# A change to a kernel

A Trainium2 kernel in raw Bass. Each change is traced through the code before it is run; then its result is given, and at the end why.

## The inputs

From the reference program:

~~~python
kernel_name = 'mk_flamingo_gated_d1_seqx_r2_c4f081'
~~~

The reference program's inputs, by name, type and shape:

~~~text
x: float32 [8, 100, 1024]
ctx_512: float32 [8, 722, 256]
g_xattn: float32 [1]
g_ffn: float32 [1]
L0_xattn_Wq: float32 [1024, 1024]
L0_xattn_Wkv_expand: float32 [2048, 256]
L0_xattn_Wout: float32 [1024, 1024]
L0_ffn_w1: float32 [4096, 1024]
L0_ffn_w2: float32 [1024, 4096]
~~~

## The kernel

This version passes the check below. Parts that the changes do not touch are left out, as marked.

~~~python
from contextlib import ExitStack
import concourse.bass as bass
from concourse import mybir
F32 = mybir.dt.float32
BF16 = mybir.dt.bfloat16
F8 = mybir.dt.float8e4
F16 = mybir.dt.float16
I16 = mybir.dt.int16
I32 = mybir.dt.int32
ALU = mybir.AluOpType
ACT = mybir.ActivationFunctionType
AX = mybir.AxisListType
P = 128
B, S, H = 8, 100, 1024
L = 256
HD = 64
F = 4096
N = B * S
HALF = N // 2
HB = B // 2
KC = H // P
LC = L // P
FC = F // P
LN_EPS = 1e-5
Q_EPS = 1e-5
Q_MAX = 127.0
BIG = 3.0e38
TINY = 1e-30
EXPONENT = 0x7F800000
TOP = 2.0 ** 14
XN_SCALE = 2.0 ** 10
NSTAGE = 4
NTILE = FC
NWI = 5
NJOB = 2 * KC
NGROUP = 4 * KC
TT = -(-N // P)
REST = N - (TT - 1) * P
NG = P // REST
NPAIR = 4
HW = FC * P // NPAIR
LAST_PAIR = NPAIR * (TT - 1)
WORK = 4 * H
CUT = 3 * P
SIDE = [slice(0, CUT), slice(CUT, N)]
WIDE = N - CUT
def flamingo_layer(nc, x_tok, x_t, ctx_t, wq, wkv, wv, wout, w1, w2, g_attn, g_ffn, out_t):
    with ExitStack() as ctx:
        def sb(name, shape, dt):
            return ctx.enter_context(nc.sbuf_tensor(name, shape, dt))
        def sem(name):
            return ctx.enter_context(nc.semaphore(name))
        def sems(names):
            return [sem(name) for name in names.split()]
        region_x = sb("region_x", [P, KC * N], F32)
# ... lines 56 to 66 left out
        region_w2 = sb("region_w2", [P, B * H], F32)
# ... lines 68 to 82 left out
        NSM = 4
# ... lines 84 to 87 left out
        NY = 4
# ... lines 89 to 92 left out
        stage = sb("stage", [P, NSTAGE, H], F32)
        region_i = sb("region_i", [P, NWI * H], I16)
        wint = region_i[:].rearrange("p (r m) -> p r m", r=NWI)
        hint = wint[:, 2:4]
        region_d = sb("region_d", [P, 2 * P + H // 2], F32)
        diag = region_d[:, 0:2 * P].rearrange("p (r m) -> p r m", r=2)
        hb = [region_c[:, c * H // 2:(c + 1) * H // 2].bitcast(BF16) for c in range(3)]\
            + [region_d[:, 2 * P:].bitcast(BF16)]
        peaks = region_d[:, 0:2 * P].rearrange("p (r m) -> p r m", r=2)
        peaks_b = region_d[:, 0:P // 2].bitcast(BF16)
        ones_b = region_d[:, 2 * P:2 * P + P // 2].bitcast(BF16)
        ident = sb("ident", [P, P], F32)
        ident_b = sb("ident_b", [P, P], BF16)
        ones = sb("ones", [P, P], F32)
        region_m = sb("region_m", [P, HB * S // 2], F32)
        mask = region_m[0:S, :].bitcast(BF16).rearrange("p (b k) -> p b k", b=HB)
        bn2 = sb("bn2", [P, B, 2, 6], F32)
        mv2 = sb("mv2", [P, B, 2], F32)
        bn, mv = bn2[0:S], mv2[0:S]
# ... lines 112 to 128 left out
        wg = sb("wg", [P, NJOB + 2], F32)
        ws = sb("ws", [P, NJOB + 1], F32)
        wi = sb("wi", [P, NJOB + 1], F32)
        pair = [ctx.enter_context(nc.psum_tensor(f"pair{i}", [P, 1024], F32)) for i in range(2)]
        bank = [p[:, i * 512:(i + 1) * 512] for p in pair for i in range(2)]
        bank += [ctx.enter_context(nc.psum_tensor(f"bank{i}", [P, 512], F32))[:, 0:512] for i in range(4, 8)]
# ... lines 135 to 138 left out
        y_out = [sem(f"y_out{r}") for r in range(NY)]
        wq_in = [sem(f"wq_in{r}") for r in range(2)]
        wkv_in = [sem(f"wkv_in{r}") for r in range(2)]
        wout_in = [sem(f"wout_in{r}") for r in range(3)]
        stage_in = [sem(f"stage_in{r}") for r in range(NSTAGE)]
        consts_made, dve_own, pool_own, act_own, gate_done = sems("consts_made dve_own pool_own act_own gate_done")
        ln1_act, ln1_var, ln1_sd, ln1_ready, x_normed = sems("ln1_act ln1_var ln1_sd ln1_ready x_normed")
        x_normed_pool, tr1_done, xn_hi, xn_lo = sems("x_normed_pool tr1_done xn_hi xn_lo")
        wv_in, v_ws, peaks_made, peak_found, ws_done = sems("wv_in v_ws peaks_made peak_found ws_done")
        w_hi, w_lo = sems("w_hi w_lo")
        proj_done, qk_out, v_out, scores_done, min_done = sems("proj_done qk_out v_out scores_done min_done")
        exp_done, rcp_done, normed, p_turned, pT_out, pv_done = sems("exp_done rcp_done normed p_turned pT_out pv_done")
        attn_out, attn_lo = sems("attn_out attn_lo")
        abs_done, mag_done, sums_done, tot_done, scale_done, w_int = sems("abs_done mag_done sums_done tot_done scale_done w_int")
        w_quant, w_sign = sems("w_quant w_sign")
        o_done, x2_out, x2_turned, mean_done, xc_done = sems("o_done x2_out x2_turned mean_done xc_done")
        ln2_var, ln2_root, k_done, xi_done, xb_done = sems("ln2_var ln2_root k_done xi_done xb_done")
        turned, turn_out, d_done, d6_in, same_made = sems("turned turn_out d_done d6_in same_made")
        hq_in = [sem(f"hq_in{c}") for c in range(NPAIR)]
        f1_done, h_done, parts_made, parts_in, s_done = sems("f1_done h_done parts_made parts_in s_done")
        h_int, hb_dve, hb_act, e_diag, e_done, e_out = sems("h_int hb_dve hb_act e_diag e_done e_out")
        f2_done, y_scaled, y_added = sems("f2_done y_scaled y_added")
        MEAN_SLOT = 14
        SUM_W1 = (0, "S", 0)
        MAX_V = (NJOB, "M", 0)
        job_slot = {4 * (c - 2): c for c in range(2, KC)} | {9 + 2 * o: KC + o for o in range(KC)}
        slot_units = {-2: [(0, "K", 0), (0, "K", 1), (0, "V", 0), (0, "V", 1), (1, "K", 0), (1, "K", 1),
                           (1, "V", 0), (1, "V", 1), (0, "M", 0)],
                      -1: [(0, "Q", 0), (1, "M", 0), (0, "Q", 1)]}
        for c in range(1, KC):
            s = 4 * (c - 1)
            slot_units[s] = [(c, "K", 0), (c, "K", 1)] if c > 1 else []
            slot_units[s + 1] = [(c, "Q", 0)]
            slot_units[s + 2] = [(c, "Q", 1)]
            slot_units[s + 3] = [(c, "V", 0), (c, "V", 1)] if c > 1 else []
        slot_units[MEAN_SLOT].append(SUM_W1)
        slot_units[4 * (KC - 1)] = slot_units.pop(4 * (KC - 1) - 2)
        slot_units[4 * (KC - 1) - 2] = slot_units.pop(4 * (KC - 1) - 3)
        slot_units[3] = [MAX_V] + slot_units[3]
        for s, job in job_slot.items():
            units = slot_units.get(s + 1, [])
            lead = [u for u in units[:1] if u[1] == "K"]
            slot_units[s + 1] = lead + [(job, "M", 0)] + units[len(lead):]
        part_of_q = {}
        for c in range(1, KC):
            s = 4 * (c - 1)
            part_of_q[s, (c, "Q", 0)] = range(2)
            if c < KC - 1:
                part_of_q[s + 1, (c, "Q", 0)] = range(2, KC)
                part_of_q[s + 1, (c, "Q", 1)] = range(1)
                part_of_q[s + 2, (c, "Q", 1)] = range(1, KC)
            else:
                part_of_q[s + 1, (c, "Q", 0)] = range(2, 5)
                part_of_q[s + 2, (c, "Q", 0)] = range(5, KC)
        unit_order = [u for s in sorted(slot_units) for u in slot_units[s]]
        NUMBER = {u: n for n, u in enumerate(unit_order)}
        begun = []
        for s in sorted(slot_units):
            begun += [u for u in slot_units[s] if u not in begun]
            begun += [u for (at, u), ks in part_of_q.items() if at == s and u not in begun]
        BANK = {u: n % 3 for n, u in enumerate(begun)}
        LAST_IN = dict(zip(begun[3:], begun))
        reader = {"K": qk_out, "Q": qk_out, "V": v_out, "S": scale_done, "M": peak_found}
        COPIED = {u: sum(reader[v[1]] is reader[u[1]] for v in unit_order[:n + 1]) for n, u in enumerate(unit_order)}
        HEAD_START = {29: (0, KC - 2), 30: (1, KC - 1), 31: (2, KC - 1)}
        def unit_copied(e, unit):
            e.wait_ge(reader[unit[1]], COPIED[unit])
        def projected(e, unit):
            e.wait_ge(proj_done, NUMBER[unit] + 1)
        ORDER = [0, 1] + [job_slot[t] for t in sorted(job_slot)]
        AT = {job: n for n, job in enumerate(ORDER)}
        EVEN = S // 16 * 16
        SUMMED = [0, 2, 4]
        OWN = [slice(1, HB, 2), slice(HB + 1, B)]
        NSUMMED = [2, 3]
        def x_loaded(e, b):
            e.wait_ge(x_in[b], 16)
            e.wait_ge(x_rest_in[b // HB], 16)
        def job_data(job):
            if job < KC:
                return wq_raw[:, job % 2], wq_p[:, job % 2], wq_in[job % 2], 16 * (job // 2 + 1)
            o = job - KC
            return wout_raw[:, o % 3], wout_p[:, :, o], wout_in[o % 3], 16 * (o // 3 + 1)
        NT = 4 * NTILE
        FIRST_ROUND = MEAN_SLOT + 1
        FFN_SLOT = 47
        def slot_of(n):
            p, k = divmod(n, NTILE)
            if p == 2:
                return 28 + k // 2 if k < 4 else 26 + k if k < 8 else 34 + (k - 8) * 10 // 24
            if p == 3:
                return FFN_SLOT - 2 + k // 2 if k < NSTAGE else FFN_SLOT + (k - NSTAGE) * 24 // 28
            return (2 * k // 5, FIRST_ROUND + 2 * k // 5)[p]
        LOADS = (0, NTILE, 2 * NTILE - NSTAGE, 3 * NTILE - NSTAGE)
        def load_of(n):
            p, k = divmod(n, NTILE)
            return LOADS[p] + k - (NSTAGE if p % 2 else 0)
        def tile_of(k):
            return (k - NSTAGE) % NTILE
# ... lines 238 to 240 left out
        LAST_SLOT = slot_of(NT - 1)
        def tiles_rounded(s):
            return [n // (2 * NTILE) * NTILE + n % NTILE for n in tiles_of.get(s, []) if n // NTILE % 2]
        def stage_tile(n):
            return stage[:, load_of(n) % NSTAGE, :]
        def stage_wait(e, n):
            e.wait_ge(stage_in[load_of(n) % NSTAGE], 16 * (load_of(n) // NSTAGE + 1))
        def abs_by_dve(t):
            return t % 2 == 1 and slot_of(t // NTILE * NTILE + t) < NGROUP
        def measured(e, t):
            e.wait_ge(mag_done if abs_by_dve(t) else abs_done, sum(abs_by_dve(v) == abs_by_dve(t) for v in range(t + 1)))
        def stage_free(e, n):
            load = load_of(n) - NSTAGE
            if load < 0:
                return
            w, i = divmod(load, 2 * NTILE - NSTAGE)
            if i < NTILE - NSTAGE:
                measured(e, w * NTILE + i)
            else:
                e.wait_ge(w_int, w * NTILE + i - (NTILE - NSTAGE) + 1)
        def by_dve(t):
            return t % 2 == 0
        def quantised(e, t):
            e.wait_ge(w_quant if by_dve(t) else w_sign, sum(by_dve(v) == by_dve(t) for v in range(t + 1)))
        def quantised_to(e, last):
            quantised(e, last)
            quantised(e, max(t for t in range(last) if by_dve(t) != by_dve(last)))
        def all_quantised(e, w):
            quantised_to(e, NTILE * (w + 1) - 1)
        def int_slot(t):
            return t % 4 if t < NTILE else (0, 1, 4)[t % 3]
        def quantised_tile(t):
            w, k = divmod(t, NTILE)
            i = tile_of(k)
            return w1_q[:, i] if w == 0 else w2_q[:, i // 4, i % 4 * KC:(i % 4 + 1) * KC]
        AT_OUTPUT_PE = {8: [("x2", 0)], 9: [("x2", 1)], 10: [("x2", 2)], 12: [("xq", 0)], 13: [("xq", 1)],
                        14: [("xq", 2)]}
        AT_OUTPUT_DVE = {8: [("stats", 0)], 9: [("stats", 1), ("absmax", 0)],
# ... lines 279 to 281 left out
        AT_OUTPUT_ACT = {38: [("centre", 0)], 39: [("centre", 1)], 40: [("round", 0), ("centre", 2)],
                         41: [("round", 1)], 42: [("round", 2), ("xq", 0)], 43: [("xq", 1), ("xq", 2)]}
        TURN_X2 = {4 * n - 11: n for n in range(3, TT)}
        TURN_XQ = {4 * n - 6: n for n in range(3, TT)}
        SPREAD_E = {0: (0, 1), 1: (2,), 2: (3,), 3: (4,), 4: (5,), 5: (6,)}
        USE = {("xq", n): n for n in range(TT)}
        TURN_H = {FFN_SLOT + 4 * t + 8: t for t in range(TT)}
        def hq_parts(t):
            if t == TT - 1:
                return [(slice(g * REST, (g + 1) * REST), g, slice(WIDE - REST, WIDE)) for g in range(NG)]
            a = t * P - SIDE[t // 3].start
            return [(slice(0, P), 0, slice(a, a + P))]
        def h_moved(e, t, c):
            e.wait_ge(hq_in[c], 16 * sum(len(hq_parts(v)) for v in range(t + 1) if c < chunks(v)))
        def turn_bank(*use):
            return bank[6 + USE[use] % 2].bitcast(BF16)
        def turn_read(e, *use):
            e.wait_ge(turn_out, USE[use] + 1)
        def was_turned(e, *use):
            e.wait_ge(turned, USE[use] + 1)
        def tokens(n):
            return min(P, N - n * P)
        def ln2_rows(n):
            a = 0 if n < 3 else 1
            return xc_rows[a][:, n % 2], xi_rows[a][:, n % 2], xb_rows[a][:, n % 2]
        def turned_to_sign(i):
            return tiles_rounded(FFN_SLOT + i - 3) if i else []
        LATE = [t for s in range(FFN_SLOT + LAST_PAIR - 2, LAST_SLOT + 1) for t in tiles_rounded(s)]
        def out_bank(u):
            return bank[u % 4]
        def chunks(t):
            return NPAIR if t < TT - 1 else 1
        def by_act(c):
            return c % 2 == 1
        def hb_made(e, t, c):
            e.wait_ge(hb_act if by_act(c) else hb_dve, 2 * t + c // 2 + 1)
        block = ctx.enter_context(nc.Block())
        @block.sync
        def _(sp):
            def load_wq(c):
                if c >= 2:
                    sp.wait_ge(w_lo, AT[c - 2] + 1)
                sp.dma_start(wq_raw[:, c % 2], wq[c]).then_inc(wq_in[c % 2], 16)
            def load_wkv(c):
                if c >= 2:
                    projected(sp, (c - 2, "V", 1))
                sp.dma_start(wkv_sb[:, c % 2], wkv[c]).then_inc(wkv_in[c % 2], 16)
            def load_wout(o):
                if o >= 3:
                    sp.wait_ge(w_lo, AT[KC + o - 3] + 1)
                sp.dma_start(wout_raw[:, o % 3], wout[o]).then_inc(wout_in[o % 3], 16)
            def load_x(half):
                bs = slice(half * HB, (half + 1) * HB)
                sp.dma_start(x_rows[EVEN:S, bs, :], x_tok[bs, EVEN:S, :].rearrange("b t f -> t b f"))\
                    .then_inc(x_rest_in[half], 16)
                for b in range(half * HB, (half + 1) * HB):
                    sp.dma_start(x_rows[0:EVEN, b, :], x_tok[b, 0:EVEN, :]).then_inc(x_in[b], 16)
            def load_tile(n):
                p, k = divmod(n, NTILE)
                if p % 2 and k < NSTAGE:
                    return
                stage_free(sp, n)
                sp.dma_start(stage_tile(n), (w1, w2)[p // 2][tile_of(k) if p % 2 else k])\
                    .then_inc(stage_in[load_of(n) % NSTAGE], 16)
            def turn_h(t):
                was_turned(sp, "xq", 2 if t < 3 else TT - 1)
                for c in range(chunks(t)):
                    hb_made(sp, t, c)
                    for rows, g, where in hq_parts(t):
                        blocks = slice((c + g) * KC, (c + g + 1) * KC)
                        sp.dma_start_transpose(hq[t > 2][:, blocks, where], hb[c][rows, :]).then_inc(hq_in[c], 16)
# ... lines 353 to 400 left out
        def _(pool):
            pool.memset(ident[:], 0.0).then_inc(pool_own, 1)
            pool.memset(ident_b[:], 0.0).then_inc(pool_own, 1)
            pool.memset(mask, 0.0).then_inc(pool_own, 1)
            pool.memset(minus_half[:], -0.5).then_inc(pool_own, 1)
            pool.memset(ones_b, 1.0).then_inc(pool_own, 1)
            pool.memset(ones[:], 1.0).then_inc(consts_made, 1)
            pool.wait_ge(pool_own, 5)
# ... lines 409 to 427 left out
            def inverse_root(n):
                pool.wait_ge(ln2_var, n + 1)
                w = tokens(n)
                nc.gpsimd.tensor_tensor(row[0:w, 2, n:n + 1], row[0:w, 0, n:n + 1], minus_half[0:w, 0:1], ALU.pow)\
                    .then_inc(ln2_root, 1)
            def round_h(t):
                pool.wait_ge(s_done, t + 1)
                for c in range(chunks(t)):
                    if t == 0 and c == 0:
                        all_quantised(pool, 0)
                    if c % 2 == 0 and 2 * t + c // 2:
                        pool.wait_ge(hb_dve, 2 * t + c // 2)
                    if c % 2 == 1 and 2 * t + c // 2:
                        pool.wait_ge(hb_act, 2 * t + c // 2)
                    nc.gpsimd.tensor_scalar(hint[:, c % 2], h_rows[:, t % 2, c, :], row[:, 8, t:t + 1], 0.0,
                                            ALU.mult, ALU.add).then_inc(h_int, 1)
            def ln1_norm(half):
                pool.wait_ge(ln1_ready, half + 1)
                for b in range(half * HB + 1, (half + 1) * HB, 2):
                    nc.gpsimd.tensor_scalar(x_rows[:, b, :], x_rows[:, b, :], tiny[:, 2, b:b + 1], tiny[:, 6, b:b + 1],
                                            ALU.mult, ALU.add).then_inc(x_normed_pool, 1)
# ... lines 449 to 469 left out
        def _(act):
            def root(dst, src):
                return nc.scalar.activation(dst, src, ACT.Sqrt)
# ... lines 473 to 484 left out
            def ln1_root(half):
                act.wait_ge(ln1_var, half + 1)
                root(tiny[:, 1, half * HB:(half + 1) * HB], tiny[:, 0, half * HB:(half + 1) * HB]).then_inc(ln1_sd, 1)
            def copy_xn(m):
                half, c = divmod(m, KC)
                act.wait_ge(tr1_done, m + 1)
                nc.scalar.copy(xn_T[:, 0, c, half * HALF:(half + 1) * HALF], bank[3 + m % 5][:, 0:HALF])\
                    .then_inc(xn_hi, 1)
            def split_hi(job):
                raw, pair, _, _ = job_data(job)
                act.wait_ge(ws_done, AT[job] + 1)
                if 2 <= job < KC:
                    projected(act, (job - 2, "Q", 1))
                nc.scalar.activation(pair[:, 0], raw, ACT.Copy, scale=ws[:, job:job + 1]).then_inc(w_hi, 1)
            def copy_unit(c, kind, half):
                projected(act, (c, kind, half))
                if c >= 2:
                    act.wait_ge(scores_done, 4 * (c - 1))
                src = bank[BANK[c, kind, half]][:, 0:HALF]
                t = slice(half * HALF, (half + 1) * HALF)
                if kind == "K":
                    nc.scalar.copy(k_T[:, c % 2, t], src).then_inc(qk_out, 1)
                else:
                    nc.scalar.activation(q_T[:, c % 2, t], src, ACT.Copy, scale=wi[:, c:c + 1]).then_inc(qk_out, 1)
            def copy_v(c, half):
                projected(act, (c, "V", half))
                nc.scalar.copy(v_rows[:, c % 2, half * HB:(half + 1) * HB, :],
                               bank[BANK[c, "V", half]][0:S, :].rearrange("p (b f) -> p b f", b=HB))\
                    .then_inc(v_out, 1)
            def sign_tile(t):
                act.wait_ge(w_int, t + 1)
                nc.scalar.activation(quantised_tile(t), wint[:, int_slot(t), :].rearrange("p (k m) -> p k m", k=KC),
                                     ACT.Sign, saturate=False).then_inc(w_sign, 1)
            def abs_tile(n):
                p, i = divmod(n, NTILE)
                stage_wait(act, n)
                if n == 2 * NTILE:
                    all_quantised(act, 0)
                t = p // 2 * NTILE + i
                before = [v for v in range(t) if not abs_by_dve(v)]
                if before:
                    measured(act, before[-1])
                nc.scalar.activation(wint[:, 0, :].bitcast(BF16), stage_tile(n), ACT.Abs, accum_out=wsum[:, p // 2, i:i + 1]).then_inc(abs_done, 1)
# ... lines 528 to 552 left out
            for s in range(NGROUP + 3):
# ... lines 554 to 570 left out
                if 2 <= s < NGROUP + 2:
# ... lines 572 to 574 left out
                        act.wait_ge(pv_done, g - 1)
                    nc.scalar.copy(pT[:, g % 2, :], bank[5 + g % 2][0:S, 0:HALF]).then_inc(pT_out, 1)
                if 4 <= s < NGROUP + 3 and s % 2 == 0:
                    q = (s - 4) // 2
                    act.wait_ge(pv_done, 2 * q + 2)
                    if q == 0:
                        act.wait_ge(v_ws, 1)
                    nc.scalar.activation(attn_T[:, 0, q // 2, (q % 2) * HALF:(q % 2 + 1) * HALF], bank[7][:, 0:HALF],
                                         ACT.Copy, scale=ws[:, NJOB:NJOB + 1]).then_inc(attn_out, 1)
                if s - 2 in job_slot:
                    split_hi(job_slot[s - 2])
                for n in tiles_of.get(s, []):
                    if n // NTILE % 2 == 0 and not abs_by_dve(n // (2 * NTILE) * NTILE + n % NTILE):
                        abs_tile(n)
            def centre(n):
                act.wait_ge(mean_done, n + 1)
                if n == 0:
                    act.wait_ge(pv_done, NGROUP)
                if n == 3:
                    act.wait_ge(o_done, 2 * KC)
# ... lines 595 to 602 left out
            def round_x(n):
                act.wait_ge(k_done, n + 1)
                if n >= 2:
                    act.wait_ge(xb_done, n - 1)
                w = tokens(n)
                xc, xi, _ = ln2_rows(n)
                nc.scalar.activation(xi[0:w], xc[0:w], ACT.Copy, scale=row[0:w, 5, n:n + 1]).then_inc(xi_done, 1)
            def copy_xq(n):
                was_turned(act, "xq", n)
                w = tokens(n)
                src = turn_bank("xq", n).rearrange("p (c t) -> p c t", c=KC)[:, :, 0:w]
                nc.scalar.copy(xq_T[:, :, n * P:n * P + w], src).then_inc(turn_out, 1)
# ... lines 615 to 626 left out
            def cast_h(t, c):
                act.wait_ge(h_int, NPAIR * t + c + 1)
                if t:
                    h_moved(act, t - 1, c)
                nc.scalar.copy(hb[c], hint[:, c % 2]).then_inc(hb_act, 1)
            def copy_e(r):
                act.wait_ge(e_done, (3, TT)[r])
                if r == 0:
                    act.wait_ge(f1_done, LAST_PAIR + 1)
                    nc.scalar.copy(e_bc[:, 0:CUT], bank[4][:, 0:CUT]).then_inc(e_out, 1)
                else:
                    nc.scalar.copy(e_bc[:, CUT:N], bank[5][:, 0:WIDE]).then_inc(e_out, 1)
# ... lines 639 to 665 left out
        def _(dve):
            count = [0]
            def link(ins):
                count[0] += 1
                ins.then_inc(dve_own, 1)
                dve.wait_ge(dve_own, count[0])
            def inv_root(hs):
                ve, r, t = (tiny[:, i, hs] for i in (0, 2, 3))
                link(nc.vector.tensor_tensor(t, r, r, ALU.mult))
                link(nc.vector.tensor_tensor(t, t, ve, ALU.mult))
                link(nc.vector.tensor_scalar(t, t, -0.5, 1.5, ALU.mult, ALU.add))
                link(nc.vector.tensor_tensor(r, r, t, ALU.mult))
            def power_below(v):
                link(nc.vector.tensor_scalar(v, v, TINY, None, ALU.max))
                link(nc.vector.tensor_scalar(v.bitcast(I32), v.bitcast(I32), EXPONENT, None, ALU.bitwise_and))
            def largest(job):
                raw, _, arrived, value = job_data(job)
                dve.wait_ge(arrived, value)
                v = wm[:, job:job + 1]
                link(nc.vector.tensor_reduce(v, raw, AX.X, ALU.max, apply_absolute_value=True))
                power_below(v)
                nc.vector.tensor_scalar(peaks_b, ident_b[:], v, 1.0 / TOP, ALU.mult, ALU.mult).then_inc(peaks_made, 1)
            def find_peak(unit, first, count):
                projected(dve, unit)
                src = bank[BANK[unit]][:, 0:count * P].rearrange("p (r m) -> p r m", r=count)
                nc.vector.tensor_reduce(wg[:, first:first + count], src, AX.X, ALU.max).then_inc(peak_found, 1)
                unit_copied(dve, unit)
            def scale(job):
                find_peak((job, "M", 0), job, 1)
                g = wg[:, job:job + 1]
                back = wi[:, NJOB:NJOB + 1]
                if job == KC:
                    dve.wait_ge(gate_done, 1)
                    link(nc.vector.tensor_scalar(back, back, gt[:, 0:1], None, ALU.mult))
                nc.vector.tensor_scalar(wi[:, job:job + 1], g, -HD ** -0.5 / XN_SCALE if job < KC else back, None,
                                        ALU.mult)
                nc.vector.reciprocal(ws[:, job:job + 1], g).then_inc(ws_done, 1)
            def split_lo(job):
                raw, pair, _, _ = job_data(job)
                dve.wait_ge(w_hi, AT[job] + 1)
                nc.vector.scalar_tensor_tensor(pair[:, 1], raw, ws[:, job:job + 1], pair[:, 0],
                                               ALU.mult, ALU.subtract).then_inc(w_lo, 1)
            def ctx_magnitude():
                dve.wait_ge(ctx_in, 16)
                link(nc.vector.tensor_reduce(wm[:, NJOB:NJOB + 1], region_c[:], AX.X, ALU.max,
                                             apply_absolute_value=True))
            def v_magnitudes():
                dve.wait_ge(wv_in, 16)
                link(nc.vector.tensor_reduce(wm[:, NJOB + 1:NJOB + 2], wv_all, AX.X, ALU.max,
                                             apply_absolute_value=True))
                for r in range(2):
                    last = nc.vector.tensor_scalar(peaks[:, r, :], ident[:], wm[:, NJOB + r:NJOB + r + 1], None,
                                                   ALU.mult)
                last.then_inc(peaks_made, 1)
            def attn_scale():
                find_peak(MAX_V, NJOB, 2)
                g = wg[:, NJOB:NJOB + 1]
                link(nc.vector.scalar_tensor_tensor(g, g, float(L), wg[:, NJOB + 1:NJOB + 2], ALU.mult, ALU.mult))
                power_below(g)
                link(nc.vector.reciprocal(ws[:, NJOB:NJOB + 1], g))
                nc.vector.tensor_scalar(wi[:, NJOB:NJOB + 1], g, 1.0 / TOP, None, ALU.mult)
                nc.vector.tensor_scalar(ws[:, NJOB:NJOB + 1], ws[:, NJOB:NJOB + 1], TOP, None, ALU.mult)\
                    .then_inc(v_ws, 1)
            def ln1_stats(b):
                x_loaded(dve, b)
                for t in range(2):
                    last = nc.vector.bn_stats(bn[:, b, t, :], x_rows[:, b, t * 512:(t + 1) * 512])
                link(last)
                link(nc.vector.bn_aggr(mv[:, b, :], bn[:, b, :, :]))
# ... lines 735 to 751 left out
            def xn_low(m):
                half, c = divmod(m, KC)
                t = slice(half * HALF, (half + 1) * HALF)
                dve.wait_ge(xn_hi, m + 1)
                nc.vector.tensor_tensor(xn_T[:, 1, c, t], bank[3 + m % 5][:, 0:HALF], xn_T[:, 0, c, t], ALU.subtract)\
                    .then_inc(xn_lo, 1)
            def copy_v(c, half):
                projected(dve, (c, "V", half))
                if c >= 2:
                    dve.wait_ge(pv_done, 4 * (c - 1))
                nc.vector.tensor_copy(v_rows[:, c % 2, half * HB:(half + 1) * HB, :],
                                      bank[BANK[c, "V", half]][0:S, :].rearrange("p (b f) -> p b f", b=HB))\
                    .then_inc(v_out, 1)
            def clip_tile(t):
                dve.wait_ge(w_int, t + 1)
                nc.vector.tensor_scalar(quantised_tile(t), wint[:, int_slot(t), :].rearrange("p (k m) -> p k m", k=KC),
                                        1.0, -1.0, ALU.min, ALU.max, saturate=False).then_inc(w_quant, 1)
            def sum_tile(n):
                p, i = divmod(n, NTILE)
                stage_wait(dve, n)
                nc.vector.tensor_reduce(wsum[:, p // 2, i:i + 1], stage_tile(n), AX.X, ALU.add,
                                        apply_absolute_value=True).then_inc(mag_done, 1)
            def sum_columns(w):
                tiles = range(NTILE * w, NTILE * (w + 1))
                measured(dve, max(t for t in tiles if abs_by_dve(t)))
                measured(dve, max(t for t in tiles if not abs_by_dve(t)))
                nc.vector.tensor_reduce(wtot[:, w, 0:1], wsum[:, w, :], AX.X, ALU.add).then_inc(sums_done, 1)
            def finish_scale(w):
                if w == 0:
                    projected(dve, SUM_W1)
                else:
                    dve.wait_ge(tot_done, 1)
                src = bank[BANK[SUM_W1] if w == 0 else 5]
                link(nc.vector.tensor_scalar(wtot[:, w, 1:2], src[:, 0:1], 1.0 / (F * H), Q_EPS,
                                             ALU.mult, ALU.max))
                link(nc.vector.reciprocal(wtot[:, w, 2:3], wtot[:, w, 1:2]))
                nc.vector.tensor_scalar(wtot[:, w, 3:4], wtot[:, w, 1:2], 1.0 / Q_MAX, None, ALU.mult)\
                    .then_inc(scale_done, 1)
# ... lines 790 to 808 left out
            def attn_low(q):
                dve.wait_ge(attn_out, q + 1)
                c, t = q // 2, slice(q % 2 * HALF, (q % 2 + 1) * HALF)
                nc.vector.scalar_tensor_tensor(attn_T[:, 1, c, t], bank[7][:, 0:HALF], ws[:, NJOB:NJOB + 1],
                                               attn_T[:, 0, c, t], ALU.mult, ALU.subtract).then_inc(attn_lo, 1)
            def invert_sums(g):
                dve.wait_ge(exp_done, g + 1)
                if g >= 2:
                    dve.wait_ge(normed, g - 1)
                nc.vector.reciprocal(srcp[:, g % 2, :], ssum[:, g % 2, :]).then_inc(rcp_done, 1)
            for s in range(NGROUP):
                if s:
                    invert_sums(s - 1)
                for g in (s, s + 1) if s % 2 == 0 else ():
                    dve.wait_ge(scores_done, g + 1)
                    nc.vector.tensor_reduce(least[:, g % 2, :],
                                            bank[3 + g % 2][0:S, 0:HALF].rearrange("p (b k) -> p b k", b=HB),
                                            AX.X, ALU.min).then_inc(min_done, 1)
                for t in tiles_rounded(s - 1):
                    if by_dve(t):
                        clip_tile(t)
                if s >= 5 and s % 2 == 1:
                    attn_low((s - 5) // 2)
                if s == MEAN_SLOT + 1:
                    finish_scale(0)
                for c, kind, half in slot_units.get(s, []):
                    if kind == "V":
                        copy_v(c, half)
                if s == 3:
                    attn_scale()
                if s - 1 in job_slot:
                    scale(job_slot[s - 1])
                if s in job_slot:
                    largest(job_slot[s])
                if s == 2:
                    v_magnitudes()
                if s - 3 in job_slot:
                    split_lo(job_slot[s - 3])
                for n in tiles_of.get(s, []):
                    if n // NTILE % 2 == 0 and abs_by_dve(n // (2 * NTILE) * NTILE + n % NTILE):
                        sum_tile(n)
                if s == MEAN_SLOT - 1:
                    sum_columns(0)
            invert_sums(NGROUP - 1)
            def gated_add(u):
                half, o = divmod(u, KC)
                dve.wait_ge(o_done, u + 1)
                if u < KC and u % 2 == 0:
                    dve.wait_ge(xT_in[u // 2], 16)
                x2 = x2_T[:, o, half * HALF:(half + 1) * HALF]
                nc.vector.scalar_tensor_tensor(x2, out_bank(u)[:, 0:HALF], wi[:, KC + o:KC + o + 1], x2,
                                               ALU.mult, ALU.add)\
                    .then_inc(x2_out, 1)
            def ln2_stats(n):
                dve.wait_ge(x2_turned, n + 1)
                w = tokens(n)
                for i in range(2):
                    last = nc.vector.bn_stats(bn2[0:w, n % 2, i, :], bank[4 + i][0:w, :])
                link(last)
                link(nc.vector.bn_aggr(mv2[0:w, n, :], bn2[0:w, n % 2, :, :]))
                nc.vector.tensor_scalar(row[0:w, 7, n:n + 1], mv2[0:w, n, 0:1], -1.0, None, ALU.mult)\
                    .then_inc(mean_done, 1)
                nc.vector.tensor_scalar(row[0:w, 0, n:n + 1], mv2[0:w, n, 1:2], LN_EPS, None, ALU.add)\
                    .then_inc(ln2_var, 1)
            def ln2_absmax(n):
                dve.wait_ge(xc_done, n + 1)
                w = tokens(n)
                link(nc.vector.tensor_reduce(row[0:w, 4, n:n + 1], ln2_rows(n)[0][0:w], AX.X, ALU.max,
                                             apply_absolute_value=True))
            def ln2_scales(n):
                dve.wait_ge(ln2_root, n + 1)
                w = tokens(n)
                ve, r, t, am, kk, d = (row[0:w, i, n:n + 1] for i in (0, 2, 3, 4, 5, 6))
                link(nc.vector.tensor_scalar(t, r, r, ve, ALU.mult, ALU.mult))
                link(nc.vector.tensor_scalar(t, t, -0.5, 1.5, ALU.mult, ALU.add))
                link(nc.vector.tensor_scalar(r, r, t, None, ALU.mult))
                link(nc.vector.tensor_scalar(am, am, r, Q_EPS, ALU.mult, ALU.max))
                link(nc.vector.reciprocal(t, am))
                nc.vector.tensor_scalar(kk, t, Q_MAX, r, ALU.mult, ALU.mult).then_inc(k_done, 1)
                nc.vector.tensor_scalar(d, am, wtot[0:w, 0, 3:4], None, ALU.mult).then_inc(d_done, 1)
            def cast_x(n):
                dve.wait_ge(xi_done, n + 1)
                if n >= 2:
                    was_turned(dve, "xq", n - 2)
                w = tokens(n)
                _, xi, xb = ln2_rows(n)
                nc.vector.tensor_copy(xb[0:w], xi[0:w]).then_inc(xb_done, 1)
# ... lines 896 to 906 left out
            def largest_h(i):
                t, c = divmod(i, NPAIR)
                dve.wait_ge(h_done, i + 1)
                last = nc.vector.tensor_reduce(h_part[:, t % 2, c:c + 1], h_rows[:, t % 2, c, :], AX.X, ALU.max,
                                               apply_absolute_value=True)
                link(last)
            def h_scales(t, am):
                link(nc.vector.tensor_scalar(am, am, Q_EPS, None, ALU.max))
                s, e = (row[:, i, t:t + 1] for i in (8, 9))
                link(nc.vector.reciprocal(s, am))
                nc.vector.tensor_scalar(s, s, Q_MAX, None, ALU.mult).then_inc(s_done, 1)
                link(nc.vector.tensor_scalar(e, am, wtot[:, 1, 3:4], gt[:, 1:2], ALU.mult, ALU.mult))
            def tile_scales(t):
                am = row[:, 4, t:t + 1]
                link(nc.vector.tensor_reduce(am, h_part[:, t % 2, :], AX.X, ALU.max))
                h_scales(t, am)
            def spread_parts():
                t = TT - 1
                nc.vector.tensor_scalar(in_group[:], groups[:], h_part[:, t % 2, 0:1], None, ALU.mult)\
                    .then_inc(parts_made, 1)
            def rest_scales():
                t = TT - 1
                dve.wait_ge(parts_in, 1)
                am = row[:, 4, t:t + 1]
                link(nc.vector.tensor_reduce(am, bank[1][:, 0:NG], AX.X, ALU.max))
                h_scales(t, am)
            def cast_h(t, c):
                dve.wait_ge(h_int, NPAIR * t + c + 1)
                if t:
                    h_moved(dve, t - 1, c)
                nc.vector.tensor_copy(hb[c], hint[:, c % 2]).then_inc(hb_dve, 1)
            def diag_e(t):
                if t >= 2:
                    dve.wait_ge(e_done, t - 1)
                w = tokens(t)
                nc.vector.tensor_scalar(diag[0:w, t % 2, 0:w], ident[0:w, 0:w], row[0:w, 9, t:t + 1], None, ALU.mult)\
                    .then_inc(e_diag, 1)
# ... lines 944 to 994 left out
        def _(pe):
            def turn_x(m):
# ... lines 997 to 1006 left out
                last.then_inc(tr1_done, 1)
            def split_product(out, w, x, ks, first, final):
                for k in ks:
                    wk = [w[:, p, k * P:(k + 1) * P] for p in range(2)]
                    xk = [x[:, p, k] for p in range(2)]
                    for n, (a, b) in enumerate(((0, 0), (0, 1), (1, 0))):
                        last = nc.tensor.matmul(out, wk[a], xk[b], start=(k == first and n == 0),
                                                stop=(k == final and n == 2))
                return last
            def project(c, kind, half, ks=range(KC)):
                out = bank[BANK[c, kind, half]]
                if (c, kind, half) in LAST_IN and 0 in ks:
                    unit_copied(pe, LAST_IN[c, kind, half])
                w = wkv_sb[:, c % 2]
                t = slice(half * HALF, (half + 1) * HALF)
                if kind in "KV":
                    pe.wait_ge(wkv_in[c % 2], 16 * (c // 2 + 1))
                    if c == 0:
                        pe.wait_ge(ctx_in, 16)
                if kind == "S":
                    last = total(0)
                elif kind == "M":
                    pe.wait_ge(peaks_made, COPIED[c, kind, half])
                    if c == NJOB:
                        last = nc.tensor.matmul(out[:, 0:2 * P], ones[:], region_d[:, 0:2 * P],
                                                start=True, stop=True)
                    else:
                        last = nc.tensor.matmul(out[:, 0:P], ones_b, peaks_b, start=True, stop=True)
                elif kind == "K":
                    for k in range(LC):
                        last = nc.tensor.matmul(out[:, 0:HALF], w[:, k, :], ctx_sb[:, k, t],
                                                start=(k == 0), stop=(k == LC - 1))
                elif kind == "V":
                    for b in range(HB):
                        n = half * HB + b
                        for k in range(LC):
                            last = nc.tensor.matmul(out[0:S, b * P:(b + 1) * P],
                                                    ctx_sb[:, k, n * S:(n + 1) * S], w[:, LC + k, :],
                                                    start=(k == 0), stop=(k == LC - 1))
                else:
                    pe.wait_ge(w_lo, AT[c] + 1)
                    if c == 0:
                        pe.wait_ge(xn_lo, KC * (half + 1))
                    last = split_product(out[:, 0:HALF], wq_p[:, c % 2], xn_T[:, :, :, t], ks, 0, KC - 1)
                if KC - 1 in ks:
                    last.then_inc(proj_done, 1)
            def scores(q):
                c, half = divmod(q, 2)
                unit_copied(pe, (c, "Q", half))
                unit_copied(pe, (c, "K", half))
                if q == 0:
                    pe.wait_ge(xn_lo, 2 * KC)
                else:
                    pe.wait_ge(exp_done, 2 * q)
                for h in range(2):
                    nc.tensor.matmul(bank[3 + h][0:S, 0:HALF], ident_b[0:S, 0:S],
                                     mask.rearrange("p b k -> p (b k)"), start=True, stop=False)
                for b in range(HB):
                    t = slice((half * HB + b) * S, (half * HB + b + 1) * S)
                    for h in range(2):
                        rows = slice(HD * h, HD * (h + 1))
                        last = nc.tensor.matmul(bank[3 + h][0:S, b * S:(b + 1) * S], q_T[rows, c % 2, t],
                                                k_T[rows, c % 2, t], start=False, stop=(b == HB - 1))
                        if b == HB - 1:
                            last.then_inc(scores_done, 1)
            def turn_p(g):
                pe.wait_ge(normed, g + 1)
                if g >= 2:
                    pe.wait_ge(pT_out, g - 1)
                for b in range(HB):
                    last = nc.tensor.transpose(bank[5 + g % 2][0:S, b * S:(b + 1) * S], sm[:, g % NSM, b, :],
                                               ident[0:S, 0:S])
                last.then_inc(p_turned, 1)
# ... lines 1080 to 1091 left out
            def total(w):
                pe.wait_ge(sums_done, w + 1)
                out = bank[BANK[SUM_W1] if w == 0 else 5]
                return nc.tensor.matmul(out[:, 0:1], ones[:], wtot[:, w, 0:1], start=True, stop=True)
            def out_proj(u, ks=range(KC)):
                half, o = divmod(u, KC)
                if 0 in ks:
                    pe.wait_ge(w_lo, NJOB)
                    if u < 3:
                        pe.wait_ge(v_out, 2 * KC)
# ... lines 1102 to 1104 left out
                    else:
                        pe.wait_ge(x2_out, u - 3)
                pe.wait_ge(attn_lo, 2 * ks[-1] + 1 + half)
                last = split_product(out_bank(u)[:, 0:HALF], wout_p[:, :, o],
                                     attn_T[:, :, :, half * HALF:(half + 1) * HALF], ks, 0, KC - 1)
# ... lines 1110 to 1126 left out
            def turn_free(*use):
                n = USE[use]
                if n == 0:
                    pe.wait_ge(pT_out, NGROUP)
                elif n == 1:
                    pe.wait_ge(attn_lo, 2 * KC)
                else:
                    pe.wait_ge(turn_out, n - 1)
            def turn_xq(n):
                pe.wait_ge(xb_done, n + 1)
                turn_free("xq", n)
                w = tokens(n)
                out = turn_bank("xq", n)
                for c in range(KC):
                    last = nc.tensor.transpose(out[:, c * P:c * P + w], ln2_rows(n)[2][0:w, c * P:(c + 1) * P],
                                               ident_b[0:w, 0:w])
                last.then_inc(turned, 1)
# ... lines 1144 to 1164 left out
            def spread_e(t):
                pe.wait_ge(e_diag, t + 1)
                if t == 0:
                    pe.wait_ge(xc_done, TT)
                    pe.wait_ge(mean_done, TT)
                w = tokens(t)
                nc.tensor.matmul(bank[4 + (t > 2)][:, t * P - SIDE[t > 2].start:t * P - SIDE[t > 2].start + w], ones[0:w, :], diag[0:w, t % 2, 0:w],
                                 start=True, stop=True).then_inc(e_done, 1)
            def gather_parts():
                pe.wait_ge(same_made, 1)
                pe.wait_ge(parts_made, 1)
                pe.wait_ge(h_done, LAST_PAIR + 1)
                nc.tensor.matmul(bank[1][:, 0:NG], same.rearrange("p g t -> p (g t)"), in_group[:],
                                 start=True, stop=True).then_inc(parts_in, 1)
            def output(u):
                half, o = divmod(u, KC)
# ... lines 1181 to 1200 left out
            for n in range(4):
                project(0, "Q", 0, range(n, n + 1))
                turn_x(KC + 4 + n)
            project(0, "Q", 0, range(4, KC))
            project(0, "Q", 1, range(4))
            project(1, "M", 0)
            project(0, "Q", 1, range(4, KC))
            for s in range(NGROUP + 3):
                if s < NGROUP and s % 2 == 0:
                    scores(s // 2)
                held = []
                for unit in slot_units.get(s, []):
                    ks = part_of_q.get((s, unit), range(KC))
                    if unit[1] == "M" and unit is not slot_units[s][-1] \
                            and slot_units[s][slot_units[s].index(unit) + 1][1] == "Q":
                        held.append(unit)
                    elif held:
                        project(*unit, ks[:2])
                        project(*held.pop())
                        project(*unit, ks[2:])
                    else:
                        project(*unit, ks)
                for (at, unit), ks in part_of_q.items():
                    if at == s and KC - 1 not in ks:
                        project(*unit, ks)
                if s in HEAD_START:
                    out_proj(HEAD_START[s][0], range(HEAD_START[s][1]))
                if 2 <= s < NGROUP + 2:
                    turn_p(s - 2)
                if s == NGROUP + 2:
                    out_proj(4)
                if s >= 4 and s % 2 == 0:
                    weigh_v(s // 2 - 2)
                if s == NGROUP + 1:
# ... lines 1235 to 1259 left out
def kernel(x, ctx_512, g_xattn, g_ffn, L0_xattn_Wq, L0_xattn_Wkv_expand, L0_xattn_Wout, L0_ffn_w1, L0_ffn_w2):
# ... lines 1261 to 1263 left out
    def a(v):
        return np.asarray(v)
    x, ctxs = a(x), a(ctx_512)
    def tiles(w):
        o, i = w.shape
        return w.reshape(o // P, P, i // P, P).transpose(0, 3, 2, 1)
# ... lines 1270 to 1287 left out
    aps = [nc.dram_tensor(k, v.shape, mybir.dt.from_np(v.dtype), kind="ExternalInput").ap() for k, v in arrays.items()]
    out = nc.dram_tensor("out_t", (KC, P, N), F32, kind="ExternalOutput").ap()
# ... lines 1290 to 1294 left out
~~~

## The check

Each version is built for the chip and then run in the instruction-level simulator with its race detector on. The run must end, and the outputs must be finite and agree with the reference within bounds. A version can fail by a data race, a semaphore race, a deadlock, NaN or inf, wrong values, a read of memory that it has not written, or a refusal by the build. The simulator fills memory that was never written with NaN and refuses most reads of bytes that still belong to an earlier tile.

## Change 1, to the kernel above

~~~diff
--- before.py
+++ after.py
@@ -99,7 +99,7 @@
         hb = [region_c[:, c * H // 2:(c + 1) * H // 2].bitcast(BF16) for c in range(3)]\
             + [region_d[:, 2 * P:].bitcast(BF16)]
         peaks = region_d[:, 0:2 * P].rearrange("p (r m) -> p r m", r=2)
-        peaks_b = region_d[:, 0:P // 2].bitcast(BF16)
+        peaks_b = region_d[:, 0:3 * P // 2].bitcast(BF16).rearrange("p (r m) -> p r m", r=3)
         ones_b = region_d[:, 2 * P:2 * P + P // 2].bitcast(BF16)
         ident = sb("ident", [P, P], F32)
         ident_b = sb("ident_b", [P, P], BF16)
@@ -145,7 +145,7 @@
         ln1_act, ln1_var, ln1_sd, ln1_ready, x_normed = sems("ln1_act ln1_var ln1_sd ln1_ready x_normed")
         x_normed_pool, tr1_done, xn_hi, xn_lo = sems("x_normed_pool tr1_done xn_hi xn_lo")
         wv_in, v_ws, peaks_made, peak_found, ws_done = sems("wv_in v_ws peaks_made peak_found ws_done")
-        w_hi, w_lo = sems("w_hi w_lo")
+        w_hi, w_lo, diag_made = sems("w_hi w_lo diag_made")
         proj_done, qk_out, v_out, scores_done, min_done = sems("proj_done qk_out v_out scores_done min_done")
         exp_done, rcp_done, normed, p_turned, pT_out, pv_done = sems("exp_done rcp_done normed p_turned pT_out pv_done")
         attn_out, attn_lo = sems("attn_out attn_lo")
@@ -175,10 +175,9 @@
         slot_units[4 * (KC - 1)] = slot_units.pop(4 * (KC - 1) - 2)
         slot_units[4 * (KC - 1) - 2] = slot_units.pop(4 * (KC - 1) - 3)
         slot_units[3] = [MAX_V] + slot_units[3]
+        peaks_at = {}
         for s, job in job_slot.items():
-            units = slot_units.get(s + 1, [])
-            lead = [u for u in units[:1] if u[1] == "K"]
-            slot_units[s + 1] = lead + [(job, "M", 0)] + units[len(lead):]
+            peaks_at.setdefault(s + (2 if job < KC else 3), []).append(job)
         part_of_q = {}
         for c in range(1, KC):
             s = 4 * (c - 1)
@@ -214,6 +213,10 @@
         def x_loaded(e, b):
             e.wait_ge(x_in[b], 16)
             e.wait_ge(x_rest_in[b // HB], 16)
+        def peak_diag(job):
+            return peaks_b[:, 0 if job < KC else 1 + job % 2]
+        def peak_out(job):
+            return bank[3 + job // KC][:, 512 - P // 2:]
         def job_data(job):
             if job < KC:
                 return wq_raw[:, job % 2], wq_p[:, job % 2], wq_in[job % 2], 16 * (job // 2 + 1)
@@ -581,8 +584,8 @@
                         act.wait_ge(v_ws, 1)
                     nc.scalar.activation(attn_T[:, 0, q // 2, (q % 2) * HALF:(q % 2 + 1) * HALF], bank[7][:, 0:HALF],
                                          ACT.Copy, scale=ws[:, NJOB:NJOB + 1]).then_inc(attn_out, 1)
-                if s - 2 in job_slot:
-                    split_hi(job_slot[s - 2])
+                for job in peaks_at.get(s, []):
+                    split_hi(job)
                 for n in tiles_of.get(s, []):
                     if n // NTILE % 2 == 0 and not abs_by_dve(n // (2 * NTILE) * NTILE + n % NTILE):
                         abs_tile(n)
@@ -684,15 +687,22 @@
                 v = wm[:, job:job + 1]
                 link(nc.vector.tensor_reduce(v, raw, AX.X, ALU.max, apply_absolute_value=True))
                 power_below(v)
-                nc.vector.tensor_scalar(peaks_b, ident_b[:], v, 1.0 / TOP, ALU.mult, ALU.mult).then_inc(peaks_made, 1)
+                nc.vector.tensor_scalar(peak_diag(job), ident_b[:], v, 1.0 / TOP, ALU.mult, ALU.mult)\
+                    .then_inc(peaks_made if job < 2 else diag_made, 1)
             def find_peak(unit, first, count):
                 projected(dve, unit)
                 src = bank[BANK[unit]][:, 0:count * P].rearrange("p (r m) -> p r m", r=count)
                 nc.vector.tensor_reduce(wg[:, first:first + count], src, AX.X, ALU.max).then_inc(peak_found, 1)
                 unit_copied(dve, unit)
+            def peak(job, s):
+                dve.wait_ge(scores_done, s + 1 + job // KC)
+                link(nc.vector.tensor_reduce(wg[:, job:job + 1], peak_out(job), AX.X, ALU.max))
             def scale(job):
-                find_peak((job, "M", 0), job, 1)
                 g = wg[:, job:job + 1]
+                if job < 2:
+                    find_peak((job, "M", 0), job, 1)
+                else:
+                    link(nc.vector.tensor_scalar(g.bitcast(I32), g.bitcast(I32), EXPONENT, None, ALU.bitwise_and))
                 back = wi[:, NJOB:NJOB + 1]
                 if job == KC:
                     dve.wait_ge(gate_done, 1)
@@ -819,6 +829,8 @@
             for s in range(NGROUP):
                 if s:
                     invert_sums(s - 1)
+                for job in peaks_at.get(s, []):
+                    peak(job, s)
                 for g in (s, s + 1) if s % 2 == 0 else ():
                     dve.wait_ge(scores_done, g + 1)
                     nc.vector.tensor_reduce(least[:, g % 2, :],
@@ -836,14 +848,14 @@
                         copy_v(c, half)
                 if s == 3:
                     attn_scale()
-                if s - 1 in job_slot:
-                    scale(job_slot[s - 1])
+                for job in peaks_at.get(s, []):
+                    scale(job)
                 if s in job_slot:
                     largest(job_slot[s])
                 if s == 2:
                     v_magnitudes()
-                if s - 3 in job_slot:
-                    split_lo(job_slot[s - 3])
+                for job in peaks_at.get(s - 1, []):
+                    split_lo(job)
                 for n in tiles_of.get(s, []):
                     if n // NTILE % 2 == 0 and abs_by_dve(n // (2 * NTILE) * NTILE + n % NTILE):
                         sum_tile(n)
@@ -1031,7 +1043,7 @@
                         last = nc.tensor.matmul(out[:, 0:2 * P], ones[:], region_d[:, 0:2 * P],
                                                 start=True, stop=True)
                     else:
-                        last = nc.tensor.matmul(out[:, 0:P], ones_b, peaks_b, start=True, stop=True)
+                        last = nc.tensor.matmul(out[:, 0:P], ones_b, peak_diag(c), start=True, stop=True)
                 elif kind == "K":
                     for k in range(LC):
                         last = nc.tensor.matmul(out[:, 0:HALF], w[:, k, :], ctx_sb[:, k, t],
@@ -1058,6 +1070,11 @@
                     pe.wait_ge(xn_lo, 2 * KC)
                 else:
                     pe.wait_ge(exp_done, 2 * q)
+                for job in peaks_at.get(2 * q, []):
+                    pe.wait_ge(diag_made, AT[job] - 1)
+                    for i in range(2):
+                        nc.tensor.matmul(peak_out(job), ones_b, peak_diag(job)[:, i * P // 2:(i + 1) * P // 2],
+                                         start=(i == 0), stop=(i == 1))
                 for h in range(2):
                     nc.tensor.matmul(bank[3 + h][0:S, 0:HALF], ident_b[0:S, 0:S],
                                      mask.rearrange("p b k -> p (b k)"), start=True, stop=False)
@@ -1208,18 +1225,8 @@
             for s in range(NGROUP + 3):
                 if s < NGROUP and s % 2 == 0:
                     scores(s // 2)
-                held = []
                 for unit in slot_units.get(s, []):
-                    ks = part_of_q.get((s, unit), range(KC))
-                    if unit[1] == "M" and unit is not slot_units[s][-1] \
-                            and slot_units[s][slot_units[s].index(unit) + 1][1] == "Q":
-                        held.append(unit)
-                    elif held:
-                        project(*unit, ks[:2])
-                        project(*held.pop())
-                        project(*unit, ks[2:])
-                    else:
-                        project(*unit, ks)
+                    project(*unit, part_of_q.get((s, unit), range(KC)))
                 for (at, unit), ks in part_of_q.items():
                     if at == s and KC - 1 not in ks:
                         project(*unit, ks)
~~~

### Trace

1. Hunks in order.
- `peaks_b` grows from 64 to 192 fp32 columns of `region_d`, viewed as three bf16 diagonals.
- Semaphore `diag_made` is added.
- The `(job, "M", 0)` units of jobs 2..15 leave `slot_units`; `peaks_at` gives those jobs a slot s+2 (wq) or s+3 (wout).
- `peak_diag` and `peak_out` are added; `peak_out` is columns 448:512 of bank 3 or 4.
- ACT runs `split_hi` by `peaks_at`.
- `largest` writes `peak_diag(job)` and increments `peaks_made` or `diag_made`.
- `peak` is added; `scale` uses `find_peak` only for jobs 0 and 1, otherwise it masks the exponent.
- DVE runs `peak` and `scale` at `peaks_at[s]`, and `split_lo` one slot later.
- PE: the M matmul reads `peak_diag(c)`; `scores` gets two extra matmuls per job; the `held` logic goes.

2. Tables. `job_slot` is 0:2, 4:3, 8:4, 12:5, 16:6, 20:7, 9:8, 11:9, 13:10, 15:11, 17:12, 19:13, 21:14, 23:15. `peaks_at` becomes 2:[2], 6:[3], 10:[4], 12:[8], 14:[5,9], 16:[10], 18:[6,11], 20:[12], 22:[7,13], 24:[14], 26:[15]. Every key is even, so `peaks_at.get(2 * q, [])` in `scores` meets each job once.

3. Are the diagonals safe? Job 2 is written in slot 0, read by PE in `scores(1)`, and DVE waits `scores_done` 3 in slot 2 before `v_magnitudes` overwrites `region_d[:, 0:2P]`. `attn_scale` in slot 3 waits for MAX_V before `largest(3)` in slot 4. Job 8 (row 1) is consumed in slot 12, and `largest(10)` follows in slot 13. Job 9 (row 2) is consumed in slot 14, and job 11 follows in slot 15. The 192 columns end below `ones_b` at column 256. Closed by `dve.wait_ge(scores_done, s + 1 + job // KC)`.

4. Semaphore `diag_made`: increments follow `largest`, in `ORDER` = 0,1,2,3,4,8,9,5,10,11,6,12,13,7,14,15. Job 2 waits 1. Job 9 (AT 6) waits 5 and job 5 (AT 7) waits 6; both match. Job 15 waits 14, the last increment. `peaks_made` gets jobs 0 and 1 and `v_magnitudes`, which is 3, and `COPIED[MAX_V]` is 3. Good.

5. Are the new matmuls legal and ordered? Two bf16 products of 64 columns accumulate into columns 448:512, with `start` on the first. The scores use columns 0:400 and their start clears bits, not data, as the Trainium skill's PSUM page states. The next `scores` waits `exp_done`, and DVE reads `peak_out` ahead of the `min_done` reductions. Each column is the sum of two powers of two, so the maximum lies between the peak and twice the peak; the exponent mask leaves a power of two. No fault here.

6. Does the order of splits still agree with `AT`? DVE and ACT now run 2,3,4,8,5,9,10,6,11,12,7,13,14,15, while `AT` has 9 before 5, 11 before 6 and 13 before 7. `split_hi(5)` waits `ws_done` 8; `scale(5)` and `scale(9)` bring 7 and 8 in the same DVE slot, so it proceeds. `split_lo(5)` waits `w_hi` 8, which ACT reaches without needing `split_lo(5)`. No deadlock from the swap.

7. The same swap at the loads: `load_wout(4)` waits `w_lo` >= `AT[9] + 1` = 7. The increments are now 6 after job 8, 7 after job 5, and 8 after job 9. At 7 the DMA may overwrite `wout_raw[:, 1]` while `split_lo(9)` still reads it as `raw`. Likewise `load_wout(6)` waits 10, met by `split_lo(6)`, while `split_lo(11)` may still read `wout_raw[:, 0]`. The SP issue loop is left out, so another wait in front of these loads cannot be excluded; the wait written inside the load no longer covers the reader.

8. Banks of the units. `BANK` is `n % 3` over `begun`, and 14 M units have gone. The new indices are: 0..8 for slot -2, 0Q0=9, 1M=10, 0Q1=11, 1Q0=12, 1Q1=13, MAX_V=14. Then c=2 has 15..20 and c=3 has 21..26. c=4 with SUM_W1 has 27..33, c=5 has 34..39, c=6 has 40..45. For c=7: K0=46, K1=47, Q0=48, V0=49, V1=50, Q1=51.
Does any reuse wait hang? 2Q1 (slot 5) waits for 2K0; 3Q0 (slot 8) waits for 2V1, copied by DVE in slot 7; 5K0 (slot 16) waits for SUM_W1, read by `finish_scale(0)` in slot 15. No cycle among these.

9. Who takes over banks 0..2 afterwards? `HEAD_START[29]` calls `out_proj(0, range(6))` into `out_bank(0)` = bank 0. Before the change 14 more units stood ahead: 7V0=63 (bank 0), 7V1=64 (bank 1), 7Q1=65 (bank 2). The line `pe.wait_ge(v_out, 2 * KC)` covered banks 0 and 1, and `out_proj(2)` in slot 31 followed `scores(15)` in slot 30, which waits `unit_copied(pe, (c, "Q", half))` for 7Q1.
Now 51 % 3 = 0, so 7Q1 is in bank 0, 7V0 in bank 1 and 7V1 in bank 2.

10. Is `out_proj(0)` ordered after ACT's `copy_unit(7, "Q", 1)`? PE projects 7Q1 in slot 28 and reaches `out_proj(0)` in slot 29, before `scores(15)`. Its printed waits are `w_lo` 16 (`split_lo(15)`, DVE slot 27), `v_out` 16 (7V1, DVE slot 27) and `attn_lo` 11 (`attn_low(10)`, DVE slot 25). None follows ACT's read of 7Q1. `turn_p(26)` waits `pT_out` 25, which is earlier too. The first matmul has `start=True` on bank 0 columns 0:400, exactly the columns that the ACT copy into `q_T` reads. The skill's PSUM page says different engines on the same bank and quadrant need a semaphore. Three lines of `out_proj` are left out, as is `weigh_v`; the printed waits order nothing here, and the diff changes neither.

11. Remaining places. `w_lo` 16 is after all splits, so `wout_p` is ready for `out_proj`. `project(5, "Q")` waits 8, when job 5 is done. `split_hi` in ACT slot s needs DVE's `scale` of slot s, whose leading waits include `exp_done` s and `scores_done` s+1 or s+2; nothing printed makes those depend on that split.

12. Weighing. The diagonals, counts and score-bank sharing hold. Two orderings are lost: the bank rotation puts 7Q1 in bank 0, where `out_proj(0)` writes with no printed wait on the copy, and the swapped split order lets `w_lo` 7 and 10 release raw buffers still to be read. Of these the raw-buffer overwrite is met earlier, unless an unseen SP wait hides it. Both are unordered accesses to the same memory, so the forecast is a data race.

Verdict before the run: it fails with a data race (chance of passing: 5 in 100).

### Result

The version failed with a data race.

~~~text
RaceCondition: Single-core race (core 0)
WRITE(region_w2) without proper synchronization with prior op READ(region_w2) which is DVE instruction #252, but this WRITE is only synchronized with DVE instructions through #251. The current op is SDMA packets on HWDGE queue of SP (qSPDynamicHW) engines 0,1,2,3,4,5,6,7,8,9,10,11,12,13,14,15 (#78 on engine 0).
Prior Instruction I-2255 : DVE TensorScalarPtr wait:S[w_hi]>=10 out=[dt.float16@region_aw_set+24064:[[29696, 128], [1, 1024]]] in=[dt.float32@region_w2_set+5120:[[8192, 128], [1, 1024]], dt.float32@ws_set+11:[[17, 128], [1, 1]], dt.float16@region_aw_set+15872:[[29696, 128], [1, 1024]]] op0=AluOpType.mult reverse0=False op1=AluOpType.subtract reverse1=False apply_transpose=False is_tensor_scalar_addr=False is_scalar_tensor_tensor=True is_tensor_tensor_scan=False negate_second_output=False  update:S[w_lo]++1
Current Instruction I-184 :  SP DMACopy wait:S[w_lo]>=10 out=[dt.float32@region_w2_set+5120:[[8192, 128], [1, 1024]]] in=[dt.float32@wout_set+786432:[[1024, 128], [1, 1024]]] queue=qSPDynamicHW mode=Copy oob_is_err=True cce_op=AluOpType.bypass single_packet=False ant_dge_precooked=True  update:S[wout_in0]+=16
~~~

## Trying a fix

Step 7 found it: SP's `w_lo` >= 10 is `load_wout(6)`, counting by `AT`; DVE #252, waiting for `w_hi` >= 10, is `split_lo(11)`, still reading `region_w2` at 5120. The lists in `peaks_at` need `ORDER`'s order. The bank takeover in steps 9 and 10 is mended too.

~~~diff
--- before.py
+++ after.py
@@ -177,5 +177,5 @@
         slot_units[3] = [MAX_V] + slot_units[3]
         peaks_at = {}
-        for s, job in job_slot.items():
+        for s, job in sorted(job_slot.items()):
             peaks_at.setdefault(s + (2 if job < KC else 3), []).append(job)
         part_of_q = {}
@@ -196,5 +196,5 @@
             begun += [u for u in slot_units[s] if u not in begun]
             begun += [u for (at, u), ks in part_of_q.items() if at == s and u not in begun]
-        BANK = {u: n % 3 for n, u in enumerate(begun)}
+        BANK = {u: (n - len(begun)) % 3 for n, u in enumerate(begun)}
         LAST_IN = dict(zip(begun[3:], begun))
         reader = {"K": qk_out, "Q": qk_out, "V": v_out, "S": scale_done, "M": peak_found}
~~~

Sorted by slot, `peaks_at` gives 9 before 5, 11 before 6 and 13 before 7, so scales and splits follow `AT` and every raw-buffer wait counts its reader. With 52 units, the new `BANK` puts 7V0, 7V1 and 7Q1 back in banks 0, 1 and 2, at the same reuse distance. No wait is added, so a deadlock is unlikely. A left-out line that fixes an early bank, or a later hidden fault, remains the risk. Chance of passing: 80 in 100.

The patched version passed the check.

The run confirms that the reported race is gone and that the patched version, not run on a chip, ends with values within bounds. The first hunk cures it without a new wait; what it gives up is the order 5 before 9, 6 before 11 and 7 before 13. "The bank takeover in steps 9 and 10 is mended too" guesses at left-out lines: no run reported that fault, and none tested the `BANK` hunk alone.

## Why change 1 failed

The rule comes from the code: `w_lo` counts splits without naming them, so a wait for `AT[job] + 1` covers the split of `job` only if that split is among the first `AT[job] + 1` issued. In the changed version jobs 6 and 11 share slot 18 with 6 first, so split 11 makes the eleventh increment, while `load_wout(6)` waits for ten. Before the change `split_hi` and `split_lo` ran at fixed distances from `job_slot`, two and three slots behind, so they kept the order in which `ORDER` sorts it, and each `AT[KC + o - 3] + 1` counted the split that read the buffer.

A chip is exposed too: the DMA may overwrite `raw` while split 11 reads it, and the Trainium skill's overview calls unsynchronised access to the same memory a real hazard. No run on a chip is shown, so corruption there was not observed.

The trace in hindsight. The forecast was right. Step 7 decided it: its pair of `load_wout(6)` and `split_lo(11)` is the reported one. Its other pair, `load_wout(4)` at 7 against `split_lo(9)`, was not the one reported; the SP issue loop is left out. In the patched version `split_lo(9)` makes the seventh increment, so that wait covers its reader as well.

Step 12 overreaches with "Two orderings are lost: the bank rotation puts 7Q1 in bank 0". The bank number recounts correctly (51 % 3 = 0), but whether the order was lost rests on left-out lines, among them those of `out_proj` and `weigh_v`. The failing run stopped at the other fault, and the patched version moves the unit to bank 2, so neither run decides it.

The `diag_made`, diagonal and score-bank closures in steps 3 to 5 stand.

To carry over. When a change reorders the operations that increment a counting semaphore, recompute every wait taken from the old order table, including the DMA loads that reuse a buffer. If one table serves several semaphores, check it against the issue order of each.
